# A change to a kernel

A Trainium2 kernel in raw Bass. Each change is traced through the code before it is run; then its result is given, and at the end why.

## The inputs

From the reference program:

~~~python
kernel_name = 'mk_flamingo_gated_d1_seqx_r8_82ab09'
~~~

The reference program's inputs, by name, type and shape:

~~~text
x: float32 [8, 128, 256]
ctx_2048: float32 [8, 128, 256]
g_xattn: float32 [1]
g_ffn: float32 [1]
L0_xattn_Wq: float32 [128, 128]
L0_xattn_bq: float32 [128]
L0_xattn_Wk: float32 [128, 128]
L0_xattn_bk: float32 [128]
L0_xattn_Wv: float32 [128, 128]
L0_xattn_bv: float32 [128]
L0_xattn_Wo: float32 [128, 128]
L0_xattn_bo: float32 [128]
L0_ffn_w_router: float32 [256, 32]
L0_ffn_corr_bias: float32 [32]
L0_ffn_gate_w: float32 [32, 256, 176]
L0_ffn_up_w: float32 [32, 256, 176]
L0_ffn_down_w: float32 [32, 176, 256]
L0_ffn_sh_gate_w: float32 [256, 352]
L0_ffn_sh_up_w: float32 [256, 352]
L0_ffn_sh_down_w: float32 [352, 256]
~~~

## The kernel

This version passes the check below. Parts that the changes do not touch are left out, as marked.

~~~python
from contextlib import ExitStack
import concourse.bass as bass
from concourse import mybir
F32 = mybir.dt.float32
F16 = mybir.dt.float16
I32 = mybir.dt.int32
U32 = mybir.dt.uint32
ALU = mybir.AluOpType
ACT = mybir.ActivationFunctionType
AXX = mybir.AxisListType.X
B, C, T = 8, 128, 256
NH, KC = 16, 8
NG, NJ = 4, 4
NE, M = 32, 176
MH = M // 2
KT = T // 128
GROUPS, TOPG, TOPK = 8, 4, 6
SCALE = float(KC) ** -0.5
# ... lines 19 to 25 stand in the diff
N = B * C
# ... lines 27 to 33 stand in the diff
WW = KT * 2 * 2 * M
WD = 2 * 2 * T
WX = WW + WD
TABLE_STEPS = 12
# ... lines 38 to 44 stand in the diff
         "B5", "NMT", "LG", "QS", "B6", "B7"]
POOL_TURNS = ["values", "weights0", "split", "context", "weights1", "weights2", "row", "weights3", "send0", "send1",
              "xT", "send2"]
# ... lines 48 to 54 left out
def build(nc, x, ctx_in, g_xattn, g_ffn, Wq, bq, Wk, bk, Wv, bv, Wo, bo, w_router, corr_bias,
          gate_w, up_w, down_w, sh_gate_w, sh_up_w, sh_down_w, out):
    with ExitStack() as stack:
        def sb(name, shape, dt=F32):
            return stack.enter_context(nc.sbuf_tensor(name, shape, dt))
        def sem(name):
            return stack.enter_context(nc.semaphore(name))
        ident = sb("ident", [128, 128])
        zeros = sb("zeros", [128, 128])
        ones = sb("ones", [128, NE])
# ... lines 65 to 71 left out
        tg = sb("tg", [128, 2])
        wr = sb("wr", [128, KT, NE])
        corr = sb("corr", [128, NE])
        xs = sb("xs", [128, B, T])
# ... lines 76 to 82 left out
        ctxb = sb("ctxb", [128, B + 1, T])
# ... lines 84 to 91 left out
        wide = sb("wide", [128, (2 * 2 * NJ * NG * T) // 2 + NP * NG * T])
# ... lines 93 to 96 left out
        vM = sb("vM", [128, 2, KT, NJ, 128])
        nmx = sb("nmx", [128, KT, NJ, NG, 32])
        Pb = wide[:, 2 * half_wide:].rearrange("p (n g t) -> p n g t", n=NP, g=NG)
        ring_w = wide[:, 0:WR * WX // 2].bitcast(F16)
        rD = sb("rD", [128, T])
        on = sb("on", [128, T])
# ... lines 103 to 108 left out
        s1 = sb("s1", [128, 1])
        xc = sb("xc", [128, T])
        xn2 = sb("xn2", [128, T])
# ... lines 112 to 118 stand in the diff
        tri16 = sb("tri16", [128, 128], F16)
# ... lines 120 to 131 stand in the diff
        filling = sb("filling", [128, PAY])
        tb = sb("tb", [128, 4, NE])
        over = sb("over", [128, NE, 8])
        cols = sb("cols", [128, 9])
        delta = sb("delta", [128, 2, NE])
        row_of = sb("row_of", [1, 128], I32)
        expert_of = sb("expert_of", [1, 128], I32)
# ... lines 139 to 146 stand in the diff
        sg = sb("sg", [128, 2, M])
# ... lines 148 to 154 stand in the diff
        bxT = sb("bxT", [128, 2, 2, KT, 128], F16)
        bsg = sb("bsg", [128, 2, M])
        bh = sb("bh", [128, 2, M])
        bhT = sb("bhT", [MH, 2, 2, 2, 128], F16)
        by = sb("by", [128, WB, T])
# ... lines 160 to 166 stand in the diff
            return ps[:, 2 * s:2 * s + 2, :].rearrange("p a b -> p (a b)")
        def od(par):
            return ps[:, 6 + par, :]
# ... lines 170 to 176 left out
        pool_setup = sem("pool_setup")
        pool_zeroed = sem("pool_zeroed")
        setup_done = sem("setup_done")
# ... lines 180 to 202 left out
        rt_step = sem("rt_step")
        w_in = [sem(f"w_in{i}") for i in range(RAW)]
# ... lines 205 to 214 left out
        y_done = sem("y_done")
        acc_done = sem("acc_done")
        fin_done = sem("fin_done")
        dp_step = sem("dp_step")
# ... lines 219 to 225 stand in the diff
        table_filled = sem("table_filled")
        table_ready = sem("table_ready")
        bx_in = [sem(f"bx_in{j}") for j in range(WB)]
# ... lines 229 to 231 left out
        bid_done = sem("bid_done")
# ... lines 233 to 235 left out
        bsilu_done = sem("bsilu_done")
        bh_done = sem("bh_done")
        bhT_filled = sem("bhT_filled")
# ... lines 239 to 251 stand in the diff
        block = stack.enter_context(nc.Block())
        def wait_filled(eng, job, n):
            eng.wait_ge(filled[slot(job)], use(job, n) + 1)
        def wait_emptied(eng, job, n):
            eng.wait_ge(emptied[slot(job)], use(job, n) + 1)
        def link(eng, semaphore, base, count):
            done = [0]
            def step(instruction):
                done[0] += 1
                assert done[0] <= count
                instruction.then_inc(semaphore, 1)
                eng.wait_ge(semaphore, base + done[0])
            return step
# ... lines 265 to 274 left out
        def blocks(eng, step, begin=lambda b, count: None):
            def steps(start, b, count):
                given = begin(b, count)
                for u in range(count):
                    step(b + u, (start + u) % WB, u, given)
            first = 2 * WB - 1
            rounds = (NB - (WB - 1) - first) // WB
            steps(0, 0, first)
            with eng.Fori(0, rounds) as t:
                steps(first, t * WB + first, WB)
            steps(first, first + WB * rounds, NB + 2 - first - WB * rounds)
        def entries(engine, row, b, count, top):
            return nc.values_load_multi_w_load_instructions(
                row[0:1, bass.ds(b, count)], engines=[engine], min_val=0, max_val=top,
                skip_runtime_bounds_check_because="the tables' entries are bounded by how they are made")[1]
        def since(b, k):
            return not isinstance(b, int) or b >= k
# ... lines 292 to 302 left out
        def _(sp):
            for i, w in enumerate((Wq, Wk, Wv, Wo)):
                sp.dma_start(wnat[:, i, :], w).then_inc(consts_in, 16)
            for i, v in enumerate((bq, bk, bv, bo)):
                sp.dma_start(bias[:, i:i + 1], v.rearrange("(p a) -> p a", a=1)).then_inc(consts_in, 16)
            sp.dma_start(ctxb[:, 0:B, :], ctx_in.rearrange("b p t -> p b t")).then_inc(ctx_in_s, 16)
            for i, v in enumerate((g_xattn, g_ffn)):
                sp.dma_start(gates[:, i:i + 1], v.partition_broadcast(128)).then_inc(consts_in, 16)
            sp.dma_start(wr[:, :, :], w_router.rearrange("(k p) e -> p k e", p=128)).then_inc(consts_in, 16)
            sp.dma_start(corr[:, :], corr_bias.partition_broadcast(128)).then_inc(consts_in, 16)
            def load_expert(par, gate, up, down):
                sp.dma_start(wraw[:, par, :, 0, :], gate.rearrange("(k p) m -> p k m", p=128)).then_inc(w_in[par], 16)
                sp.dma_start(wraw[:, par, :, 1, :], up.rearrange("(k p) m -> p k m", p=128)).then_inc(w_in[par], 16)
# ... lines 316 to 325 stand in the diff
                for i in range(4):
                    r = n * 4 + i
                    sp.wait_ge(w_lo, r * 2 + 2)
                    if kind < B - 1:
                        load_expert(i, gate_w[r + RAW], up_w[r + RAW], down_w[r + RAW])
                    elif i < 2:
                        half = slice(i * M, (i + 1) * M)
                        load_expert(i, sh_gate_w[:, half], sh_up_w[:, half], sh_down_w[half, :])
                    if kind > 0 or i > 0:
                        sp.wait_ge(stored, r * 16)
                    sp.dma_start(PACK[r], pk[:, i % 2, :]).then_inc(stored, 16)
            periods(sp, period)
            sp.wait_ge(stored, 16 * NE)
            sp.wait_ge(p_used, 8 * B)
            def fetch_expert(e, u):
                sp.dma_start(ring_w[:, WX * u:WX * u + WX], PACK[e]).then_inc(experts_in, 16)
            for e in range(WR):
# ... lines 343 to 348 stand in the diff
                    last_block = sp.value_load(blocks_to[0:1, bass.ds(t * WR + u, 1)], min_val=1, max_val=NB + 1)
# ... lines 350 to 363 stand in the diff
            sp.wait_ge(out_done, 16 * (B // 2))
        @block.gpsimd
        def _(pool):
            pool.sem_inc(send_tick, 1)
            pool.wait_ge(memsets, 1)
            nc.gpsimd.affine_select(out=ident[:, :], in_=zeros[:, :], compare_op=ALU.not_equal, fill=1.0, base=0,
                                    pattern=[[-1, 128]], channel_multiplier=1).then_inc(pool_setup, 1)
            nc.gpsimd.affine_select(out=ob[:, 0:NG], in_=zeros[:, 0:NG], compare_op=ALU.not_equal, fill=1.0,
                                    base=-ROW, pattern=[[-32, NG]], channel_multiplier=1).then_inc(pool_setup, 1)
            nc.gpsimd.affine_select(out=tri[:, :], in_=zeros[:, :], compare_op=ALU.is_ge, fill=1.0, base=0,
                                    pattern=[[-1, 128]], channel_multiplier=1).then_inc(pool_setup, 1)
            nc.gpsimd.iota(counting[:, 0:NE + 1], pattern=[[CAP, NE + 1]], base=1, channel_multiplier=0)\
                .then_inc(pool_setup, 1)
            nc.gpsimd.iota(counting[:, NE + 1:2 * NE + 2], pattern=[[CAP, NE + 1]], base=0, channel_multiplier=1)\
# ... lines 378 to 385 stand in the diff
                nc.gpsimd.tensor_tensor(qkl[:, :, :], qk32[:, :, :], qkh[:, :, :], ALU.subtract).then_inc(split_lo, 1)
            def mask_v(par):
                for s in range(KT):
                    for J in range(NJ):
                        cols = slice(KC * J, KC * J + KC)
                        nc.gpsimd.tensor_tensor(
                            vM[:, par, s, J, :].rearrange("p (g c) -> p g c", c=32)[:, :, cols],
                            v32[:, s, :].rearrange("p (g c) -> p g c", c=32)[:, :, cols],
                            zeros[:, :].rearrange("p (g c) -> p g c", c=32)[:, :, cols], ALU.add).then_inc(v_masked, 1)
            def place_ctx(b):
                nc.gpsimd.tensor_tensor(ctxv[:, 0:128], ctxb[:, b, 0:128], zeros[:, :], ALU.add).then_inc(ctx_placed, 1)
                nc.gpsimd.tensor_tensor(ctxv[:, 128:T], ctxb[:, b, 128:T], zeros[:, :], ALU.add).then_inc(ctx_placed, 1)
            pool.wait_ge(ctx_in_s, 16)
            place_ctx(0)
            for tile in (vM[:, :, :, :, :], q2M[:, :, :, :, :]):
                nc.gpsimd.memset(tile, 0.0).then_inc(pool_zeroed, 1)
# ... lines 402 to 408 stand in the diff
            pool.wait_ge(proj0_filled, 1)
            place_ctx(1)
            def low_weights(r, i):
# ... lines 412 to 414 left out
                nc.gpsimd.tensor_tensor(W[:, par, :, 1, :], wraw[:, i, :, :, :].rearrange("p k a m -> p k (a m)"),
                                        W[:, par, :, 0, :], ALU.subtract).then_inc(w_lo, 1)
                nc.gpsimd.tensor_tensor(D[:, par, :, 1, :], draw[:, i, :, :], D[:, par, :, 0, :], ALU.subtract)\
                    .then_inc(w_lo, 1)
# ... lines 419 to 431 stand in the diff
            def send(c, par, ks=range(TOPK)):
                if ks[0] == 0:
# ... lines 434 to 436 left out
                    nc.gpsimd.tensor_tensor(tick[:, 0:1], zeros[:, 0:1], zeros[:, 0:1], ALU.add).then_inc(send_tick, 1)
                for k in ks:
                    nc.gpsimd.indirect_dma_start(XS, bass.IndirectOffsetOnAxis(ap=place[:, par, k:k + 1], axis=0),
                                                 pay[:, par, :], None).then_inc(sent[par], 16)
            def period(kind, n):
                par = kind % 2
                for job in POOL_TURNS:
# ... lines 444 to 452 left out
                    elif job == "xT" and has(kind, "XT"):
                        c = n - 2
                        wait_emptied(pool, "XT", n)
                        nc.gpsimd.tensor_tensor(xT[:, c, :, 1, :], xT32[:, :, :], xT[:, c, :, 0, :], ALU.subtract)\
# ... lines 457 to 462 left out
                    elif job == "row" and has(kind, "WO"):
                        fill_row(n, par)
                    elif job[0:4] == "send" and has(kind, "RK"):
                        k = 2 * int(job[4])
# ... lines 467 to 491 stand in the diff
            act.wait_ge(consts_in, 16 * 12)
            act.activation(tg[:, :], gates[:, :], ACT.Tanh).then_inc(tanh_done, 1)
# ... lines 494 to 496 left out
            def evacuate_qkv(src, semaphore, each):
# ... lines 498 to 501 left out
                act.activation(v32[:, :, :], src[:, 512:768].rearrange("p (a b) -> p a b", a=KT), ACT.Copy)\
# ... lines 503 to 521 left out
            act.wait_ge(setup_done, 2)
# ... lines 523 to 528 left out
            def scale_weights(r, i, kind):
                act.wait_ge(w_in[i], (r - i) * (48 // RAW) + 48)
                act.activation(wraw[:, i, :, :, :], wraw[:, i, :, :, :], ACT.Copy, scale=WS).then_inc(w_scaled, 1)
                act.activation(draw[:, i, :, :], draw[:, i, :, :], ACT.Copy, scale=WS).then_inc(w_scaled, 1)
# ... lines 533 to 535 left out
                act.activation(D[:, i % 2, :, 0, :], draw[:, i, :, :], ACT.Copy).then_inc(d_hi, 1)
            def period(kind, n):
                par = kind % 2
                c = n - 2
                for job in TURNS:
# ... lines 541 to 575 left out
                    elif job == "LG":
                        wait_filled(act, job, n)
                        act.wait_ge(rt_step, ROUTE_STEPS * c)
                        act.activation(el[:, :], ring(job)[:, 0:NE], ACT.Exp, scale=-1.0).then_inc(emptied[slot(job)], 1)
            periods(act, period)
            def high(i, buf, fresh=False):
# ... lines 582 to 584 left out
                act.activation(hT[:, buf, 0, :, :], ps[0:MH, 2 + buf, 0:256].rearrange("p (c t) -> p c t", c=2),
                               ACT.Copy).then_inc(hT_hi, 1)
            for i in range(2 * B):
                buf = i % 2
# ... lines 589 to 591 left out
                act.activation(sg[:, buf, :], ps[:, buf, 0:M], ACT.Silu, scale=1.0 / WS).then_inc(silu_done, 1)
                if i >= 1:
                    high(i - 1, 1 - buf, i < 3)
# ... lines 595 to 601 stand in the diff
            def fetch(b, j, row):
                if since(b, WB):
                    act.wait_ge(bid_done, b - WB + 1)
                act.dma_start(bx[:, j, :], XS[bass.ds(row, 128)]).then_inc(bx_in[j], 16)
            def keep_xT(b, buf):
                if not until(b):
                    return
                loads = act.value_load(loads_of[0:1, bass.ds(b, 1)], min_val=16, max_val=16 * NE)
                act.wait_ge(experts_in, loads)
                act.wait_ge(bxT_filled, b + 1)
                if since(b, 2):
                    act.wait_ge(bgu_done, b - 1)
                act.activation(bxT[:, buf, :, :, :],
                               ps[:, 6 + buf, :].bitcast(F16)[:, 0:512].rearrange("p (a k t) -> p a k t", a=2, k=KT),
                               ACT.Copy).then_inc(bxT_done, 1)
            def begin(b, count):
                return entries(mybir.EngineType.Activation, row_of, b + WB - 1, count, SPARE)
            def step(b, j, u, rows):
                buf = j % 2
                keep_xT(b + 1, 1 - buf)
                if until(b):
                    act.wait_ge(bgu_done, b + 1)
                    if isinstance(b, int) and b >= 2:
                        act.wait_ge(bh_done, b - 1)
                    act.activation(bsg[:, buf, :], ps[:, buf, 0:M], ACT.Silu, scale=1.0 / WS).then_inc(bsilu_done, 1)
                if until(b + WB - 1):
                    fetch(b + WB - 1, (j + WB - 1) % WB, rows[u])
                if since(b, 1) and until(b - 1):
                    act.wait_ge(bhT_filled, b)
                    if since(b, 3):
# ... lines 632 to 641 stand in the diff
                fetch(b, b, first_rows[b])
            keep_xT(0, 0)
            blocks(act, step, begin)
        @block.tensor
        def _(pe):
# ... lines 647 to 651 left out
            pe.wait_ge(pool_setup, 1)
# ... lines 653 to 662 left out
            def stack_rows(dst, side, semaphore):
                for J in range(NJ):
                    cols = slice(T * J, T * J + T)
# ... lines 666 to 676 left out
            pe.wait_ge(setup_done, 2)
# ... lines 678 to 716 left out
            def rank(c, dst, semaphore):
                pe.wait_ge(rt_step, ROUTE_STEPS * (c + 1))
# ... lines 719 to 771 left out
            def gate_up(i, k, par, fresh):
                buf = k % 2
# ... lines 774 to 790 left out
            def down(i, buf, par, fresh):
                pe.wait_ge(hT_lo, i + 1)
                if not fresh:
                    pe.wait_ge(acc_done, i - 1 + B)
# ... lines 795 to 804 left out
            for i in range(2 * B + 2):
# ... lines 806 to 819 left out
                if i == TABLE_AT:
                    pe.wait_ge(tb_step, TABLE_STEPS)
# ... lines 822 to 825 left out
            def turn_x(b, j):
                if not until(b):
                    return
                buf = j % 2
                pe.wait_ge(bx_in[j], (b - j) * 4 + 16)
                for k in range(2 * KT):
                    part = slice(128 * k, 128 * k + 128)
# ... lines 833 to 837 left out
            def step(b, j, u, places):
                buf = j % 2
                place_2, place_0 = places[u], places[u + 2]
                turn_x(b + 1, (j + 1) % WB)
                if until(b):
                    pe.wait_ge(bxT_done, b + 1)
                    n = 0
                    for k in range(KT):
                        for a, w in ((0, 0), (0, 1), (1, 0)):
                            last = pe.matmul(ps[:, buf, 0:2 * M], bxT[:, buf, a, k, :],
                                             ring_w[:, bass.ds(place_0 + (2 * k + w) * 2 * M, 2 * M)],
                                             start=(n == 0), stop=(n == 5))
                            n += 1
                    last.then_inc(bgu_done, 1)
                if since(b, 1) and until(b - 1):
                    pe.wait_ge(bh_done, b)
                    for c in range(2):
                        last = pe.transpose(ps[0:MH, 3 - buf, 128 * c:128 * c + 128],
                                            bh[:, 1 - buf, MH * c:MH * c + MH], ident[:, :])
                    last.then_inc(bhT_filled, 1)
                if since(b, 2) and until(b - 2):
                    pe.wait_ge(bhT_done, b - 1)
                    n = 0
                    for c in range(2):
                        for a, w in ((0, 0), (0, 1), (1, 0)):
                            last = pe.matmul(ps[:, 4 + buf, 0:T], bhT[:, buf, a, c, :],
                                             ring_w[0:MH, bass.ds(place_2 + (WW + (2 * c + w) * T), T)],
                                             start=(n == 0), stop=(n == 5))
                            n += 1
                    last.then_inc(by_filled, 1)
            pe.wait_ge(acc_done, 3 * B)
# ... lines 869 to 873 left out
        def _(dve):
            dve.memset(zeros[:, :], 0.0).then_inc(memsets, 1)
            for tile in (nmx[:, :, :, :, :], pick[:, :, :, :, :, :], onesM[:, :, :]):
                dve.memset(tile, 0.0).then_inc(memsets, 1)
            dve.memset(filling[:, :], 0.0).then_inc(memsets, 1)
            dve.memset(ctxb[:, B, :], 0.0).then_inc(memsets, 1)
            dve.memset(ones[:, :], 1.0).then_inc(memsets, 1)
            dve.memset(ones16[:, :], 1.0).then_inc(memsets, 1)
            dve.memset(pk[64:128, :, WW:WX], 0.0).then_inc(memsets, 1)
# ... lines 883 to 885 left out
            dve.memset(delta[:, 0, 0:NE - 1], float(WX)).then_inc(memsets, 1)
            by_slot = delta[:, 0, :].rearrange("p (a b) -> p a b", b=WR)
            dve.wait_ge(memsets, 12)
            dve.memset(by_slot[:, 0:NE // WR - 1, WR - 1], -float(WX * (WR - 1))).then_inc(memsets, 1)
            dve.memset(delta[:, 1, 0:NE - 1], 1.0).then_inc(memsets, 1)
            dve.memset(emsum[:, :], 0.0).then_inc(dp_step, 1)
# ... lines 892 to 903 stand in the diff
                for r in rows:
                    for J in range(NJ):
                        dve.tensor_copy(pick[:, which, J, :, r, :], by_group[:, J, :, :])
            dve.tensor_reduce(onesrow[:, :], ob[:, 0:NG], AXX, ALU.max).then_inc(setup_done, 1)
            dve.wait_ge(setup_done, 2)
            dve.wait_ge(x_in, 16)
            for b in range(B):
                dve.bn_stats(st[:, b, :], xs[:, b, :]).then_inc(ln1, 1)
# ... lines 912 to 937 left out
            for k in range(B):
                dve.memset(acc[:, k, :], 0.0).then_inc(acc_done, 1)
# ... lines 940 to 949 left out
            def stack_maxima(n, par, kind):
# ... lines 951 to 953 left out
                dve.tensor_tensor(q2S[:, :, :], ring("NMT").rearrange("p (j t) -> p j t", j=NJ), qS[:, par, :, :],
                                  ALU.add).then_inc(emptied[slot("NMT")], 1)
# ... lines 956 to 969 left out
            def residual(n):
# ... lines 971 to 976 left out
                step(dve.scalar_tensor_tensor(out=xs[:, c, :], in0=wo_t[:, :], scalar=1.0, in1=xs[:, c, :],
                                              op0=ALU.mult, op1=ALU.add, accum_out=st2[:, 0:1]))
                step(dve.tensor_scalar(mv2[:, 0:1], st2[:, 0:1], 1.0 / T, None, ALU.mult))
                step(dve.tensor_scalar(xc[:, :], xs[:, c, :], mv2[:, 0:1], None, ALU.subtract))
                step(dve.scalar_tensor_tensor(out=wo_t[:, :], in0=xc[:, :], scalar=1.0, in1=xc[:, :], op0=ALU.mult,
                                              op1=ALU.mult, accum_out=st2[:, 1:2]))
                step(dve.tensor_scalar(ve2[:, :], st2[:, 1:2], 1.0 / T, EPS, ALU.mult, ALU.add))
            def norm_x1(n, kind):
                c = n - 2
                if kind > 2:
                    wait_filled(dve, "XT", n - 1)
                dve.wait_ge(pay_step, 3 * c)
                step = link(dve, rs_step, (RSQRT_STEPS + 1) * c, RSQRT_STEPS + 1)
# ... lines 990 to 996 stand in the diff
                q = row(2).rearrange("p (g q) -> p g q", q=NQ)
                pair = q.rearrange("p g (a b) -> p g a b", b=2)
                hi, lo = row(3, 16), row(4, 16)
                hv, lv = hi.rearrange("p (g a) -> p g a", a=2), lo.rearrange("p (g a) -> p g a", a=2)
                def best(values, width, count, r):
                    dve.tensor_copy(row(r + 1, 8), values[:, 0:8])
                    step(dve.max(row(r, 8), values))
                    kth = row(r, 8)[:, count - 1:count]
                    step(dve.tensor_scalar(row(r + 1, width), values, kth, None, ALU.is_gt))
                    step(dve.tensor_reduce(row(r + 2, 1), row(r + 1, width), AXX, ALU.add))
                    step(dve.tensor_scalar(row(r + 3, width), values, kth, None, ALU.is_equal))
                    step(dve.tensor_tensor_scan(row(r + 4, width), ones[:, 0:width], row(r + 3, width), row(r + 2, 1),
# ... lines 1009 to 1019 left out
                elif part == 1:
                    step(dve.tensor_tensor(row(5, 8), hv[:, :, 0], hv[:, :, 1], ALU.max))
                    step(dve.tensor_tensor(row(6, 8), hv[:, :, 0], hv[:, :, 1], ALU.min))
                    step(dve.tensor_tensor(row(7, 8), lv[:, :, 0], lv[:, :, 1], ALU.max))
                    step(dve.tensor_tensor(row(8, 8), row(6, 8), row(7, 8), ALU.max))
                    step(dve.tensor_tensor(row(9, 8), row(5, 8), row(8, 8), ALU.add))
                    gm = best(row(9, 8), 8, TOPG, 10)
                    gmb = gm.unsqueeze(2).to_broadcast([128, GROUPS, NQ])
                    step(dve.tensor_tensor(row(16).rearrange("p (g q) -> p g q", q=NQ), q, gmb, ALU.mult))
                    step(dve.tensor_scalar(row(9, 8), gm, -1.0, 3.0e38, ALU.add, ALU.mult))
                    step(dve.tensor_tensor(row(17).rearrange("p (g q) -> p g q", q=NQ),
                                           row(16).rearrange("p (g q) -> p g q", q=NQ),
                                           row(9, 8).unsqueeze(2).to_broadcast([128, GROUPS, NQ]), ALU.add))
# ... lines 1033 to 1040 stand in the diff
                step(dve.tensor_tensor(dp[:, 1, :], dp[:, 0, :], em16[:, :], ALU.mult))
                dve.tensor_copy(dp[:, 2, 8:16], dp[:, 1, 0:8])
                step(dve.max(dp[:, 2, 0:8], dp[:, 1, :]))
                step(dve.tensor_scalar(place[:, par, :], dp[:, 2, 0:TOPK], -1.0, None, ALU.add))
                step(dve.tensor_tensor(emsum[:, :], emsum[:, :], em16[:, :], ALU.add))
            def high_weights(r, i, kind):
# ... lines 1047 to 1050 left out
                dve.tensor_copy(W[:, par, :, 0, :], wraw[:, i, :, :, :].rearrange("p k a m -> p k (a m)"))\
# ... lines 1052 to 1094 left out
            def low(i, buf):
                dve.wait_ge(hT_hi, i + 1)
                dve.tensor_tensor(hT[:, buf, 1, :, :], ps[0:MH, 2 + buf, 0:256].rearrange("p (c t) -> p c t", c=2),
                                  hT[:, buf, 0, :, :], ALU.subtract).then_inc(hT_lo, 1)
            def add(i):
                k = i % B
                dve.wait_ge(y_done, i + 1)
                dve.wait_ge(acc_done, i + 1)
                dve.scalar_tensor_tensor(out=acc[:, k, :], in0=ps[:, 4 + i % 2, 0:T], scalar=1.0 / WS, in1=acc[:, k, :],
                                         op0=ALU.mult, op1=ALU.add).then_inc(acc_done, 1)
            def make_table():
                dve.wait_ge(counts_filled, 1)
                n_e = od(1)[:, 0:NE]
                step = link(dve, tb_step, 0, TABLE_STEPS)
                step(dve.tensor_tensor(pad_place[:, 0:NE], n_e, pad_row[:, 0:NE], ALU.add))
                step(dve.tensor_tensor(over[:, :, :], n_e.unsqueeze(2).to_broadcast([128, NE, 8]), full, ALU.is_gt))
                step(dve.tensor_reduce(tb[:, 0, :], over[:, :, :], AXX, ALU.add))
                step(dve.tensor_tensor_scan(tb[:, 1, :], ones[:, 0:NE], tb[:, 0, :], zeros[:, 0:1], ALU.mult, ALU.add))
                b = number[:, 0:1]
                step(dve.scalar_tensor_tensor(out=tb[:, 2, :], in0=tb[:, 1, :], scalar=b, in1=ones[:, 0:NE],
                                              op0=ALU.is_le, op1=ALU.mult, accum_out=cols[:, 0:1]))
                step(dve.scalar_tensor_tensor(out=tb[:, 3, :], in0=tb[:, 1, :], scalar=b, in1=tb[:, 0, :],
                                              op0=ALU.is_le, op1=ALU.mult, accum_out=cols[:, 1:2]))
                step(dve.tensor_tensor(cols[:, 2:3], b, cols[:, 1:2], ALU.subtract))
                step(dve.tensor_scalar(cols[:, 3:4], cols[:, 2:3], 128.0, None, ALU.mult))
                step(dve.scalar_tensor_tensor(out=cols[:, 4:5], in0=cols[:, 0:1], scalar=float(CAP), in1=cols[:, 3:4],
                                              op0=ALU.mult, op1=ALU.add))
                step(dve.tensor_scalar(cols[:, 6:7], cols[:, 4:5], float(SPARE), None, ALU.min))
                for k in range(2):
# ... lines 1124 to 1130 stand in the diff
                    if i >= 2:
                        dve.wait_ge(hT_filled, i - 1)
                    dve.scalar_tensor_tensor(out=h[:, i % 2, :], in0=ps[:, i % 2, M:2 * M], scalar=1.0 / WS,
                                             in1=sg[:, i % 2, :], op0=ALU.mult, op1=ALU.mult).then_inc(h_done, 1)
                if 1 <= i <= 2 * B:
                    low(i - 1, (i - 1) % 2)
                if i >= 3:
                    add(i - 3)
                if i == RANK_AT:
                    dve.wait_ge(rank7_filled, 1)
                    dve.tensor_tensor(dp[:, 0, :], od(0)[:, 0:NE], first_row, ALU.add).then_inc(rank7_read, 1)
# ... lines 1142 to 1145 left out
                if i == TABLE_AT:
                    dve.wait_ge(table_filled, 1)
                    row, weights, expert = (od(0)[0:1, 128 * k:128 * k + 128] for k in range(3))
                    dve.tensor_scalar(loads_of[:, :], expert, 1.0, 16.0, ALU.add, ALU.mult)
                    dve.tensor_copy(row_of[:, :], row)
                    dve.tensor_copy(place_of[:, 2:130], weights)
                    dve.tensor_copy(expert_of[:, :], expert).then_inc(table_ready, 1)
            for b in range(B):
                dve.wait_ge(acc_done, 2 * B + b + 1)
                dve.scalar_tensor_tensor(out=xs[:, b, :], in0=acc[:, b, :], scalar=tg[:, 1:2], in1=xs[:, b, :],
                                         op0=ALU.mult, op1=ALU.add).then_inc(fin_done, 1)
            def begin(b, count):
                return entries(mybir.EngineType.DVE, expert_of, b, count, NE - 1)
            def step(b, j, u, experts):
                buf = j % 2
# ... lines 1161 to 1171 stand in the diff
                                      bhT[:, 1 - buf, 0, :, :], ALU.subtract).then_inc(bhT_done, 1)
                if since(b, 2) and until(b - 2):
                    dve.wait_ge(by_filled, b)
                    dve.tensor_scalar(by[:, (j - 2) % WB, :], ps[:, 4 + buf, 0:T], 1.0 / WS, None, ALU.mult)\
# ... lines 1176 to 1189 stand in the diff
        "L0_xattn_Wv", "L0_xattn_bv", "L0_xattn_Wo", "L0_xattn_bo", "L0_ffn_w_router", "L0_ffn_corr_bias",
        "L0_ffn_gate_w", "L0_ffn_up_w", "L0_ffn_down_w", "L0_ffn_sh_gate_w", "L0_ffn_sh_up_w", "L0_ffn_sh_down_w"]
_OUT = (8, 128, 256)
# ... lines 1193 to 1205 left out
~~~

## The check

Each version is built for the chip and then run in the instruction-level simulator with its race detector on. The run must end, and the outputs must be finite and agree with the reference within bounds. A version can fail by a data race, a semaphore race, a deadlock, NaN or inf, wrong values, a read of memory that it has not written, or a refusal by the build. The simulator fills memory that was never written with NaN and refuses most reads of bytes that still belong to an earlier tile. The race detector takes semaphore waits and drains, with what follows from them, as order. Queue order serves between TensorE's matmuls and transposes, except in the row-tile case below; on another engine it does not order a compute instruction's write after an earlier compute instruction's read, whatever the distance. It also counts as data races, when nothing orders them, two engines on one PSUM bank and 32-partition quadrant, reads included; two matmuls from different row tiles of one tiling mode into one bank and quadrant; and two Pool instructions in which different Q7 cores both read or both write the same 16 partitions, the cores being counted from each operand's start partition. A wait on an engine's compute instruction covers its earlier compute instructions. Most reads of SBUF or PSUM bytes last written under another tensor's name are refused, padding included.

## Change 1, to the kernel above

~~~diff
--- before.py
+++ after.py
@@ -19,7 +19,7 @@
 EPS = 1e-5
 WS = 64.0
 ROW = 3 * KC
-ROUTE_STEPS = 29
+ROUTE_STEPS = 30
 RSQRT_STEPS = 11
 RSQRT_C = -2.0 ** 13
 DISPATCH_STEPS = 4
@@ -27,7 +27,8 @@
 CAP = N + 128
 SPARE = NE * CAP
 NB = (N * TOPK + NE * 127) // 128
-PAY = T + 1 + NE
+PAY = T + 2 * NE
+DUMP = TOPK * N
 RAW = 4
 WB = 4
 WR = 8
@@ -38,7 +39,7 @@
 PACK_AT = ["PROJ", "B2", "A5", "B5"]
 RANK_AT, COUNT_AT, TABLE_AT = 0, 2, 5
 PADS_AT = 4
-POOL_PADS = NE - (2 * B - PADS_AT)
+SP_PADS = NE - (2 * B - PADS_AT)
 RING = 3
 NP = 4
 TURNS = ["A0", "A1", "A2", "WO", "PROJ", "B0", "A3", "B1", "A4", "B2", "XT", "A5", "B3", "KS", "A6", "B4", "A7", "RK",
@@ -112,7 +113,8 @@
         pay = sb("pay", [128, 2, PAY])
         pay16 = [pay[:, i, 0:T].bitcast(F16) for i in range(2)]
         xT32 = sb("xT32", [128, KT, 128])
-        xT = sb("xT", [128, B, KT, 2, 128], F16)
+        xT_room = sb("xT", [128, B * KT * 128])
+        xT = xT_room[:, :].bitcast(F16).rearrange("p (b k a t) -> p b k a t", b=B, k=KT, a=2)
         el = sb("el", [128, NE])
         rt = sb("rt", [128, 24, NE])
         tri = sb("tri", [128, 128])
@@ -120,12 +122,14 @@
         ones16 = sb("ones16", [128, 128], F16)
         em16 = sb("em16", [128, NE], F16)
         emsum = sb("emsum", [128, NE], F16)
-        counting = sb("counting", [128, 2 * (NE + 1) + (B + 1) + 8 * NE], I32)
-        counts = sb("counts", [128, 2 * (NE + 1) + (B + 1) + 8 * NE])
+        counting = sb("counting", [128, 2 * (NE + 1) + (B + 1) + 8 * NE + B + 1], I32)
+        counts = sb("counts", [128, 2 * (NE + 1) + (B + 1) + 8 * NE + B + 1])
         first_row = counts[:, 0:NE]
         pad_row = counts[:, NE + 1:2 * NE + 2]
         number = counts[:, 2 * NE + 2:2 * NE + 3 + B]
-        full = counts[:, 2 * NE + 3 + B:].rearrange("p (e k) -> p e k", k=8)
+        full = counts[:, 2 * NE + 3 + B:10 * NE + 3 + B].rearrange("p (e k) -> p e k", k=8)
+        first_slot = counts[:, 10 * NE + 3 + B:10 * NE + 4 + 2 * B]
+        slot_base = sb("slot_base", [128, 2])
         dp = sb("dp", [128, 3, NE])
         place = sb("place", [128, 2, TOPK], U32)
         pad_place = sb("pad_place", [128, NE], U32)
@@ -139,8 +143,9 @@
         loads_of = sb("loads_of", [1, 128], I32)
         place_of = sb("place_of", [1, 2 + 128], I32)
         blocks_to = sb("blocks_to", [1, NE], I32)
-        wraw = sb("wraw", [128, RAW, KT, 2, M])
-        draw = sb("draw", [MH, RAW, 2, T])
+        raw = sb("raw", [128, RAW * (KT * 2 * M + 2 * T)])
+        wraw = raw[:, 0:RAW * KT * 2 * M].rearrange("p (i k a m) -> p i k a m", i=RAW, k=KT, a=2)
+        draw = raw[0:MH, RAW * KT * 2 * M:].rearrange("p (i c n) -> p i c n", i=RAW, c=2)
         pk = sb("pk", [128, 2, WX], F16)
         W = pk[:, :, 0:WW].rearrange("p b (k a m) -> p b k a m", k=KT, a=2)
         D = pk[0:MH, :, WW:WX].rearrange("p b (c a n) -> p b c a n", c=2, a=2)
@@ -148,7 +153,11 @@
         h = sb("h", [128, 2, M])
         hT = sb("hT", [MH, 2, 2, 2, 128], F16)
         acc = sb("acc", [128, B, T])
-        acc1 = vM[:, :, :, :, :].rearrange("p a b c d -> p (a b c d)").rearrange("p (b t) -> p b t", b=B)
+        six = TOPK * T
+        parts = [raw[:, six * i:six * (i + 1)] for i in range(3)]
+        parts += [acc[:, :, :].rearrange("p b t -> p (b t)")[:, 0:six],
+                  vM[:, :, :, :, :].rearrange("p a b c d -> p (a b c d)")[:, 0:six], xT_room[:, 0:six],
+                  wide[:, WR * WX // 2:WR * WX // 2 + six], ctxb[:, :, :].rearrange("p b t -> p (b t)")[:, 0:six]]
         bx = sb("bx", [128, WB, PAY])
         bid = sb("bid", [128, WB], U32)
         ident16 = sb("ident16", [128, 128], F16)
@@ -160,7 +169,7 @@
         tick = sb("tick", [128, 2])
         XS = nc.dram_tensor("rows_by_expert", (SPARE + 128, PAY), F32).ap()
         PACK = nc.dram_tensor("split_weights", (NE, 128, WX), F16).ap()
-        SUM = [nc.dram_tensor(f"routed_sum{i}", (N + 128, T), F32).ap() for i in range(2)]
+        PICKED = nc.dram_tensor("picked_rows", (DUMP + 128, T), F32).ap()
         ps = stack.enter_context(nc.psum_tensor("ps", [128, 8, 512], F32))
         def ring(job):
             s = slot(job)
@@ -219,7 +228,6 @@
         sent = [sem("sent0"), sem("sent1")]
         pads_sent = sem("pads_sent")
         more_pads_sent = sem("more_pads_sent")
-        zeroed = sem("zeroed")
         rank7_filled = sem("rank7_filled")
         counts_filled = sem("counts_filled")
         tb_step = sem("tb_step")
@@ -239,13 +247,12 @@
         bhT_done = sem("bhT_done")
         by_filled = sem("by_filled")
         by_done = sem("by_done")
-        added = [sem("added0"), sem("added1")]
-        odd_sum_in = sem("odd_sum_in")
-        even_sum_in = [sem("even_sum_in0"), sem("even_sum_in1")]
+        placed = [sem(f"placed{j}") for j in range(WB)]
+        part_in = [sem(f"part_in{b}") for b in range(B)]
         tail_sum = sem("tail_sum")
         pay_step = sem("pay_step")
         send_tick = sem("send_tick")
-        add_tick = sem("add_tick")
+        place_tick = sem("place_tick")
         rank7_read = sem("rank7_read")
         out_ready = sem("out_ready")
         out_done = sem("out_done")
@@ -316,10 +323,6 @@
                 sp.dma_start(draw[:, par, :, :], down.rearrange("(c p) n -> p c n", p=MH)).then_inc(w_in[par], 16)
             for e in range(RAW):
                 load_expert(e, gate_w[e], up_w[e], down_w[e])
-            sp.wait_ge(acc_done, B)
-            for total in SUM:
-                sp.dma_start(total[0:N].rearrange("(b p) t -> p b t", p=128), acc[:, :, :]).then_inc(zeroed, 16)
-            sp.dma_start(SUM[1][N:N + 128], acc[:, 0, :]).then_inc(zeroed, 16)
             def period(kind, n):
                 if kind >= B:
                     return
@@ -343,6 +346,10 @@
                 if e >= 1:
                     sp.wait_ge(experts_in, 16 * e)
                 fetch_expert(e, e)
+            sp.wait_ge(tb_step, 1)
+            for e in range(0, SP_PADS, 4):
+                for i, row in enumerate(entries(mybir.EngineType.SP, pad_place, e, 4, SPARE)):
+                    sp.dma_start(XS[bass.ds(row, 128)], filling[:, :]).then_inc(pads_sent, 16)
             sp.wait_ge(table_ready, 1)
             with sp.Fori(0, NE // WR - 1) as t:
                 for u in range(WR):
@@ -350,14 +357,11 @@
                     sp.wait_ge(experts_in, t * (16 * WR) + 16 * (u + WR))
                     sp.wait_ge(by_filled, last_block)
                     fetch_expert(t * WR + (WR + u), u)
-            half = B // 2
-            sp.wait_ge(added[1], 16 * (NB // 2))
-            sp.dma_start(acc1[:, :, :], SUM[1][0:N].rearrange("(b p) t -> p b t", p=128)).then_inc(odd_sum_in, 16)
-            sp.wait_ge(added[0], 16 * ((NB + 1) // 2))
-            for i in range(2):
-                sp.dma_start(acc[:, half * i:half * i + half, :],
-                             SUM[0][128 * half * i:128 * half * (i + 1)].rearrange("(b p) t -> p b t", p=128))\
-                  .then_inc(even_sum_in[i], 16)
+            for j in range(WB):
+                sp.wait_ge(placed[j], 16 * ((NB - j + WB - 1) // WB))
+            for b in range(B):
+                sp.dma_start(parts[b], PICKED[TOPK * 128 * b:TOPK * 128 * (b + 1)].rearrange("(p k) t -> p (k t)", k=TOPK))\
+                  .then_inc(part_in[b], 16)
             for b in range(0, B, 2):
                 sp.wait_ge(out_ready, b + 2)
                 sp.dma_start(out[b:b + 2].rearrange("b p t -> p b t"), xs[:, b:b + 2, :]).then_inc(out_done, 16)
@@ -378,8 +382,12 @@
                 .then_inc(pool_setup, 1)
             nc.gpsimd.iota(counting[:, 2 * NE + 2:2 * NE + 3 + B], pattern=[[128, B + 1]], base=0, channel_multiplier=1)\
                 .then_inc(pool_setup, 1)
-            nc.gpsimd.iota(counting[:, 2 * NE + 3 + B:], pattern=[[0, NE], [128, 8]], base=0, channel_multiplier=0)\
-                .then_inc(pool_setup, 1)
+            nc.gpsimd.iota(counting[:, 2 * NE + 3 + B:10 * NE + 3 + B], pattern=[[0, NE], [128, 8]], base=0,
+                           channel_multiplier=0).then_inc(pool_setup, 1)
+            nc.gpsimd.iota(counting[:, 10 * NE + 3 + B:10 * NE + 3 + 2 * B], pattern=[[TOPK * 128, B]], base=-1,
+                           channel_multiplier=TOPK).then_inc(pool_setup, 1)
+            nc.gpsimd.iota(counting[:, 10 * NE + 3 + 2 * B:10 * NE + 4 + 2 * B], pattern=[[0, 1]], base=DUMP,
+                           channel_multiplier=1).then_inc(pool_setup, 1)
             nc.gpsimd.memset(kM[:, :, :, :, :], 0.0).then_inc(pool_zeroed, 1)
             def split_low(p):
                 pool.wait_ge(split_hi, p + 1)
@@ -402,7 +410,6 @@
             pool.wait_ge(setup_done, 2)
             pool.wait_ge(pool_zeroed, 3)
             nc.gpsimd.dma_start(XS[SPARE:SPARE + 128], filling[:, :]).then_inc(sent[0], 16)
-            nc.gpsimd.dma_start(SUM[0][N:N + 128, 0:T], filling[:, 0:T]).then_inc(sent[1], 16)
             pool.wait_ge(qkv0_ready, 3)
             split_low(0)
             mask_v(0)
@@ -419,13 +426,13 @@
             def fill_row(n, par):
                 c = n - 2
                 if not isinstance(n, int) or n > 3:
-                    pool.wait_ge(sent[par], (c - par) * (8 * TOPK) + 16)
+                    pool.wait_ge(sent[par], (c - par) * (8 * TOPK) + (16 if par == 0 else 0))
                 pool.wait_ge(rs_step, (RSQRT_STEPS + 1) * (c + 1))
                 no = zeros[:, :].unsqueeze(1).to_broadcast([128, KT, 128])
                 high, low = (pay16[par][:, T * i:T * i + T].rearrange("p (k t) -> p k t", k=KT) for i in range(2))
                 x = xn2[:, :].rearrange("p (k t) -> p k t", k=KT)
                 nc.gpsimd.tensor_tensor(high, x, no, ALU.add).then_inc(pay_step, 1)
-                nc.gpsimd.tensor_tensor(pay[:, par, T:T + 1], number[:, bass.ds(c, 1)], zeros[:, 0:1], ALU.add)\
+                nc.gpsimd.tensor_tensor(slot_base[:, par:par + 1], first_slot[:, bass.ds(c, 1)], zeros[:, 0:1], ALU.add)\
                     .then_inc(pay_step, 1)
                 pool.wait_ge(pay_step, 3 * c + 2)
                 nc.gpsimd.tensor_tensor(low, x, high, ALU.subtract).then_inc(pay_step, 1)
@@ -467,25 +474,16 @@
                         send(n - 3, 1 - par, range(k, k + 2))
             periods(pool, period)
             send(B - 1, (B - 1) % 2)
-            pool.wait_ge(tb_step, 1)
-            for e in range(POOL_PADS):
-                nc.gpsimd.indirect_dma_start(XS, bass.IndirectOffsetOnAxis(ap=pad_place[:, e:e + 1], axis=0),
-                                             filling[:, :], None).then_inc(pads_sent, 16)
-            def add_block(b, j, u, given):
+            def place_block(b, j, u, given):
                 if not until(b):
                     return
-                buf = j % 2
                 pool.wait_ge(by_done, b + 1)
                 pool.wait_ge(bid_done, b + 1)
-                if since(b, 2):
-                    pool.wait_ge(added[buf], (b - buf) * 8)
-                pool.wait_ge(add_tick, b)
-                nc.gpsimd.tensor_tensor(tick[:, 1:2], zeros[:, 0:1], zeros[:, 0:1], ALU.add).then_inc(add_tick, 1)
-                nc.gpsimd.indirect_dma_start(SUM[buf], bass.IndirectOffsetOnAxis(ap=bid[:, j:j + 1], axis=0),
-                                             by[:, j, :], None, compute_op=ALU.add).then_inc(added[buf], 16)
-            pool.wait_ge(zeroed, 16 * 3)
-            pool.wait_ge(sent[1], 16)
-            blocks(pool, add_block)
+                pool.wait_ge(place_tick, b)
+                nc.gpsimd.tensor_tensor(tick[:, 1:2], zeros[:, 0:1], zeros[:, 0:1], ALU.add).then_inc(place_tick, 1)
+                nc.gpsimd.indirect_dma_start(PICKED, bass.IndirectOffsetOnAxis(ap=bid[:, j:j + 1], axis=0),
+                                             by[:, j, :], None).then_inc(placed[j], 16)
+            blocks(pool, place_block)
         @block.scalar
         def _(act):
             act.dma_start(xs[:, :, :], x.rearrange("b p t -> p b t")).then_inc(x_in, 16)
@@ -595,7 +593,7 @@
                 if i == PADS_AT:
                     act.wait_ge(tb_step, 1)
                 if i >= PADS_AT:
-                    e = POOL_PADS + i - PADS_AT
+                    e = SP_PADS + i - PADS_AT
                     row, = entries(mybir.EngineType.Activation, pad_place, e, 1, SPARE)
                     act.dma_start(XS[bass.ds(row, 128)], filling[:, :]).then_inc(more_pads_sent, 16)
             high(2 * B - 1, 1)
@@ -632,10 +630,10 @@
                         act.wait_ge(by_filled, b - 1)
                     act.activation(bhT[:, 1 - buf, 0, :, :], ps[0:MH, 3 - buf, 0:256].rearrange("p (c t) -> p c t", c=2),
                                    ACT.Copy).then_inc(bhT_hi, 1)
-            for par in range(2):
-                act.wait_ge(sent[par], 16 * TOPK * B // 2 + 16)
-            act.wait_ge(pads_sent, 16 * POOL_PADS)
-            act.wait_ge(more_pads_sent, 16 * (NE - POOL_PADS))
+            act.wait_ge(sent[0], 16 * TOPK * B // 2 + 16)
+            act.wait_ge(sent[1], 16 * TOPK * B // 2)
+            act.wait_ge(pads_sent, 16 * SP_PADS)
+            act.wait_ge(more_pads_sent, 16 * (NE - SP_PADS))
             act.wait_ge(table_ready, 1)
             first_rows = entries(mybir.EngineType.Activation, row_of, 0, WB - 1, SPARE)
             for b in range(WB - 1):
@@ -892,12 +890,12 @@
             dve.wait_ge(memsets, 14)
             for J in range(NJ):
                 dve.memset(onesM[:, J, :].rearrange("p (g c) -> p g c", c=32)[:, :, KC * J:KC * J + KC], 1.0)
-            dve.wait_ge(pool_setup, 7)
+            dve.wait_ge(pool_setup, 9)
             dve.tensor_copy(tri16[:, :], tri[:, :])
             dve.tensor_copy(ident16[:, :], ident[:, :])
             dve.tensor_copy(counts[:, :], counting[:, :]).then_inc(setup_done, 1)
             dve.wait_ge(setup_done, 1)
-            dve.tensor_copy(filling[:, T:T + 1], number[:, B:B + 1])
+            dve.tensor_copy(filling[:, T + NE:PAY], first_slot[:, B:B + 1].to_broadcast([128, NE]))
             dve.memset(full[:, :, 0], -1.0)
             by_group = ident[:, :].rearrange("p (g j c) -> p j g c", g=NG, j=NJ)
             for which, rows in enumerate(((0, 1), (2,), (0, 2), (1,))):
@@ -990,7 +988,7 @@
                 inverse_root(step, ve2[:, :], (s0[:, :], s1[:, :]))
                 step(dve.tensor_scalar(xn2[:, :], xc[:, :], s0[:, 0:1], 1.0 / RSQRT_C, ALU.mult, ALU.mult))
             def route(part, c, par):
-                step = link(dve, rt_step, c * ROUTE_STEPS + (0, 5, 20)[part], (5, 15, 9)[part])
+                step = link(dve, rt_step, c * ROUTE_STEPS + (0, 5, 20)[part], (5, 15, 10)[part])
                 NQ = NE // GROUPS
                 def row(i, w=NE):
                     return rt[:, i, 0:w]
@@ -1033,8 +1031,10 @@
                 else:
                     em = best(row(17), NE, TOPK, 18)
                     dve.wait_ge(pay_step, 3 * c + 3)
-                    step(dve.scalar_tensor_tensor(out=pay[:, par, T + 1:PAY], in0=em, scalar=1.0 / WS, in1=row(1),
+                    step(dve.scalar_tensor_tensor(out=pay[:, par, T:T + NE], in0=em, scalar=1.0 / WS, in1=row(1),
                                                   op0=ALU.mult, op1=ALU.mult))
+                    step(dve.tensor_tensor_scan(pay[:, par, T + NE:PAY], ones[:, 0:NE], em, slot_base[:, par:par + 1],
+                                                ALU.mult, ALU.add))
                     step(dve.tensor_copy(em16[:, :], em))
             def dispatch(c, par):
                 step = link(dve, dp_step, DISPATCH_STEPS * c + 1, DISPATCH_STEPS)
@@ -1124,7 +1124,6 @@
                     step(dve.scalar_tensor_tensor(out=tb[:, 2, :], in0=tb[:, 1, :], scalar=b, in1=delta[:, k, :],
                                                   op0=ALU.is_le, op1=ALU.mult, accum_out=cols[:, 7 + k:8 + k]))
                 dve.tensor_scalar(blocks_to[:, :], tb[0:1, 1, :], 1.0, None, ALU.add)
-            dve.wait_ge(zeroed, 16 * 3)
             for i in range(2 * B + 3):
                 if i < 2 * B:
                     dve.wait_ge(silu_done, i + 1)
@@ -1161,11 +1160,11 @@
                 if until(b):
                     dve.wait_ge(bsilu_done, b + 1)
                     dve.scalar_tensor_tensor(out=bh[:, buf, :], in0=ps[:, buf, M:2 * M],
-                                             scalar=bx[:, j, bass.ds(experts[u] + (T + 1), 1)], in1=bsg[:, buf, :],
+                                             scalar=bx[:, j, bass.ds(experts[u] + T, 1)], in1=bsg[:, buf, :],
                                              op0=ALU.mult, op1=ALU.mult).then_inc(bh_done, 1)
                     if since(b, WB):
-                        dve.wait_ge(added[buf], (b - buf) * 8 - 16)
-                    dve.tensor_copy(bid[:, j:j + 1], bx[:, j, T:T + 1]).then_inc(bid_done, 1)
+                        dve.wait_ge(placed[j], (b - j) * (16 // WB))
+                    dve.tensor_copy(bid[:, j:j + 1], bx[:, j, bass.ds(experts[u] + (T + NE), 1)]).then_inc(bid_done, 1)
                 if since(b, 1) and until(b - 1):
                     dve.wait_ge(bhT_hi, b)
                     dve.tensor_tensor(bhT[:, 1 - buf, 1, :, :], ps[0:MH, 3 - buf, 0:256].rearrange("p (c t) -> p c t", c=2),
@@ -1176,14 +1175,14 @@
                        .then_inc(by_done, 1)
             dve.wait_ge(fin_done, B)
             blocks(dve, step, begin)
-            dve.wait_ge(odd_sum_in, 16)
             for b in range(B):
-                dve.scalar_tensor_tensor(out=xs[:, b, :], in0=acc1[:, b, :], scalar=tg[:, 1:2], in1=xs[:, b, :],
-                                         op0=ALU.mult, op1=ALU.add).then_inc(tail_sum, 1)
-            for b in range(B):
-                dve.wait_ge(even_sum_in[b // (B // 2)], 16)
-                dve.wait_ge(tail_sum, b + 1)
-                dve.scalar_tensor_tensor(out=xs[:, b, :], in0=acc[:, b, :], scalar=tg[:, 1:2], in1=xs[:, b, :],
+                picked = parts[b]
+                dve.wait_ge(part_in[b], 16)
+                step = link(dve, tail_sum, 3 * b, 3)
+                step(dve.tensor_tensor(picked[:, 0:3 * T], picked[:, 0:3 * T], picked[:, 3 * T:6 * T], ALU.add))
+                step(dve.tensor_tensor(picked[:, 0:T], picked[:, 0:T], picked[:, T:2 * T], ALU.add))
+                step(dve.tensor_tensor(picked[:, 0:T], picked[:, 0:T], picked[:, 2 * T:3 * T], ALU.add))
+                dve.scalar_tensor_tensor(out=xs[:, b, :], in0=picked[:, 0:T], scalar=tg[:, 1:2], in1=xs[:, b, :],
                                          op0=ALU.mult, op1=ALU.add).then_inc(out_ready, 1)
     return nc
 _INS = ["x", "ctx_2048", "g_xattn", "g_ffn", "L0_xattn_Wq", "L0_xattn_bq", "L0_xattn_Wk", "L0_xattn_bk",
~~~

### Trace

1. Hunks in order.
- `ROUTE_STEPS` 29→30; `PAY` = 256+64 = 320; `DUMP` = 6·1024 = 6144; `POOL_PADS` renamed `SP_PADS` = 32-12 = 20.
- `xT` becomes an F16 view of `xT_room`; `counting`/`counts` grow by 9 columns; new `first_slot`, `slot_base`.
- `wraw` and `draw` become views of `raw`; `acc1` is replaced by eight `parts`; `SUM` by DRAM `PICKED`.
- Semaphores: `zeroed`, `added` and the sum loads go; `placed[4]`, `part_in[8]`, `place_tick` come.
- SP: zeroing dropped, 20 pad DMAs added, tail loads changed.
- Pool: two iotas added, the `SUM` fill dropped, `fill_row` changed, `add_block` → `place_block`.
- ACT: pad index and final waits.
- DVE: setup, `route`, `bid`, tail sum.

2. Step counts. Part 1 of `route` prints five steps, `best`, and three more, in a budget of 15, so `best` takes 7. Part 2 is now 7+3 = 10, and its base 20 ends at 30. `rank` waits for `ROUTE_STEPS * (c + 1)`, which covers `em16`. Consistent.

3. Columns. 2·33+9+256 = 331 was the old width, and 10·32+3+8 = 331 is the start of `first_slot`; it ends at 340, the new width. `full` is 75:331. Iota increments: three affine selects, three earlier iotas, then three more make 9, matching `dve.wait_ge(pool_setup, 9)`. Every column is written before the copy to `counts`.

4. Slot values. `first_slot[p, c]` = 768c + 6p - 1. The scan computes state·1 + em from that start, so the first chosen expert gets 768c+6p and the sixth 768c+6p+5. For c=7, p=127 the last is 6143. Every row below 6144 gets one writer if six experts are chosen; the tie handling in `best` is partly left out, but is unchanged. The tail view `(p k) t -> p (k t)` starts at 768b and matches.

5. Is `slot_base[par]` overwritten while DVE still needs it? For c=2 Pool waits for `sent[0]` ≥ 112: the initial 16 plus six sends of c=0. For c=3 it waits for `sent[1]` ≥ 96, six sends of c=1, now without the removed fill's 16. Those sends follow `place`, computed from `em16` after the scan. DVE reads after `pay_step` 3c+3, beyond Pool's second increment. The final waits are 400 and 384, as issued. Closed.

6. Payload. `pay` columns 0:256 come from Pool, 256:288 from the weights and 288:320 from the scan. `filling` is zero, then columns 288:320 get DUMP+p. The dynamic read tops out at 31+288 = 319. `setup_done` 2 follows the copy, before Pool sends `filling`. Nothing is unwritten.

7. SP pads. Loads are at e = 0,4,8,12,16, four each: 20 DMAs. ACT does e = 20..31. ACT waits for 320 and 192, all of them. Could SP block? Before the pads it fetches eight experts, then waits for `tb_step`, raised by DVE in the shared-expert stage, whose weights are already loaded. Nothing there needs a later SP instruction. No cycle.

8. `parts` bounds. `raw` has 2816+2048 = 4864 columns and three parts need 4608. `wide` has 12288; the part occupies 9728..11264, above `ring_w`. `acc`, `vM` and `xT_room` have 2048, `ctxb` 2304; each part needs 1536. The tensor names stay the same. The earlier users of these bytes finish before the block phase: the shared-expert chain and `fin_done` precede DVE's `blocks`, and all `placed` waits follow `by_done`. SP itself waits for `p_used` and `w_lo`. Closed.

9. `placed` totals. NB = 10208//128 = 79. SP's waits count 20, 20, 20, 19 DMAs, summing to 79. `blocks` runs b=0..6, then 17 rounds from 7, then 75..80; slot = b mod 4 throughout. At b=4 DVE waits for `placed[0]` ≥ 16; at b=75, j=3, it waits for 288, eighteen completions. Block b-4's `by` is done at step b-2, so there is no deadlock. The next increment on a slot comes only after that wait, so no semaphore race. `by[(j-2)%4]` at step b replaces block b-6, waited for at step b-2.

10. Do two placements touch the same DRAM row? Real slots are unique. Padding is not: every `filling` row p carries DUMP+p, whichever expert or block it sits in. An expert's pads begin again at p=0, so the last blocks of two experts with partial blocks both name DUMP+0. A block of the spare region `XS[SPARE:SPARE+128]` names all of DUMP..DUMP+127.

11. Can two such blocks be in flight together? Take b=76 and b=77 as spare blocks, which arise when the used block count leaves several of the 79 over. NB is the maximum with every expert's remainder costing 127 rows; ordinary counts leave blocks spare. Block 76 waits for `by_done` 77, `bid_done` 77 and `place_tick` 76, then issues the DMA incrementing `placed[0]`. Block 77 waits for `by_done` 78, `bid_done` 78 and `place_tick` 77. That tick is raised by a Pool `tensor_tensor` issued before block 76's DMA, so it says nothing of the DMA. `bid_done` 78 implies the placements only through block 73. No wait covers block 76's data.

12. Does queue order help? The Trainium skill's DMA page says that two DMAs through the same engine are not ordered, a later one may finish first, and the ordering an author has is the completion semaphore. The old code had that: `pool.wait_ge(added[buf], (b - buf) * 8)` ordered b after b-2 on each `SUM`, each with its own dump rows. The replacement drops that wait and puts every placement into one tensor, where nothing orders b after b-1. Both writes hold zeros, since pad weights are zero, so no value changes; the overlap of two writes remains.

13. Would the detector see it? The passing code leaves the two sends of a `send` call unordered into `XS`, and runs Pool sends beside ACT pads. Those rows are disjoint, so a detector using actual rows accepts them. One counting an indirect destination as the whole tensor would not, and one skipping indirect destinations would miss this fault. The printed lines do not decide between actual rows and skipping.

14. Tail. `part_in[b]` is separate for each load. Three linked DVE adds use `tail_sum` 3b..3b+3, then `out_ready` feeds SP. The slices 0:768 and 768:1536 do not overlap; then 256-wide sums add all six. `PICKED` is fully written in the rows read, and DUMP rows are never read. Values agree with the old sum.

15. Space growth is about 1 KiB per partition and the total cannot be formed from the printed lines.

16. Weighing: counts, addresses, slot reuse and numerical results close. The remaining fault is the write-after-write on the DUMP rows of `PICKED` between neighbouring padded or spare blocks, ordered by no wait. The forecast is a data race, tempered by the doubt whether the detector resolves indirect rows.

Verdict before the run: it fails with a data race (chance of passing: 45 in 100).

### Result

The version failed with a data race.

~~~text
RaceCondition: Single-core race (core 0)
WRITE(picked_rows) without proper synchronization with prior op WRITE(picked_rows) that updates placed2 to 48, but this WRITE only waited on placed2 >= 32. Both are SDMA packets (numbered per (queue, engine) ring, over the whole run, in the order their producers registered them): prior is packet #59 on SWDGE queue 0 (qPoolDynamic) engine 4; current is packet #60 on SWDGE queue 0 (qPoolDynamic) engine 0: different SDMA engines of one queue, and nothing but a waited semaphore orders packets across engines. Remedy: wait the earlier DMA's semaphore before issuing the later one, or keep every packe [cut]
Prior Instruction I-1408 :  PL DMACopy out=[dt.float32@picked_rows_set:[[256, 6272], [1, 256]]] in=[dt.float32@by_set+512:[[1024, 128], [1, 256]], dt.uint32@bid_set+2:[[4, 128], [1, 1]], R[Pool_last_index_1406]] queue=qPoolDynamic mode=Copy oob_is_err=True cce_op=AluOpType.bypass single_packet=False ant_dge_precooked=False  update:S[placed2]+=16
Current Instruction I-1381 :  PL DMACopy out=[dt.float32@picked_rows_set:[[256, 6272], [1, 256]]] in=[dt.float32@by_set+768:[[1024, 128], [1, 256]], dt.uint32@bid_set+3:[[4, 128], [1, 1]], R[Pool_last_index_1379]] queue=qPoolDynamic mode=Copy oob_is_err=True cce_op=AluOpType.bypass single_packet=False ant_dge_precooked=False  update:S[placed3]+=16
~~~

## Trying a fix

Steps 10 and 11 found this. `placed2` 48 is block 10's placement, I-1408; I-1381, on `placed3`, waited only for 32, block 6's. Both write `picked_rows`. The message's remedy is cut. Each placement must wait for its predecessor's full increment, which covers partial and spare blocks alike.

~~~diff
--- before.py
+++ after.py
@@ -480,4 +480,7 @@
                 pool.wait_ge(by_done, b + 1)
                 pool.wait_ge(bid_done, b + 1)
+                if since(b, 1):
+                    prior = (j - 1) % WB
+                    pool.wait_ge(placed[prior], (b - 1 - prior) * (16 // WB) + 16)
                 pool.wait_ge(place_tick, b)
                 nc.gpsimd.tensor_tensor(tick[:, 1:2], zeros[:, 0:1], zeros[:, 0:1], ALU.add).then_inc(place_tick, 1)
~~~

Block 11 now waits for `placed[2]` at 48, block 4 for `placed[3]` at 16, and so by induction every earlier placement has landed. The next increment of the awaited semaphore is issued by Pool after the wait, so no semaphore race arises, and no placement depends on a later one, so no deadlock. The remaining risk is a fault hidden in the tail loads or in the reused bytes behind `parts`; that is small against the closed write overlap. Chance of passing: 85 in 100.

The patched version passed the check.

The pass confirms that ordering the placements closes the race, with no second fault behind it; the patched version was not run on a chip. It adds more order than needed: disjoint blocks wait as well, so one placement is in flight at a time, where the kernel before the change allowed two. "Each placement must wait for its predecessor's full increment" is too strong: dump rows of their own for each expert and each spare block would also separate the writes.

## Why change 1 failed

The deciding rule stands in the message and on the Trainium skill's DMA page: packets on different SDMA engines of one queue are ordered by a waited semaphore, not by the queue. The kernel before the change waited on `added[buf]` and alternated two `SUM` tensors, each with its own dump rows, so two placements in flight never shared a destination.

On a chip no output would suffer: padding has zero weights, and the tail loads read only rows below 6144. Only the checker objects.

The trace in hindsight. Steps 10 to 12 decided it, and they hold. Step 11 took spare blocks 76 and 77 as its example; the pair caught, blocks 10 and 11, is the partial-block case that step 10 had named, since at least 48 blocks are in use and neither of these is a spare one. Step 13's doubt is settled: the check does not skip indirect writes, and it does not take each as a write of the whole tensor either, since the indirect sends of one `send` call into `XS` pass with no wait between them in the printed loop. Step 2 inferred the length of `best` from its budget, as part of it is left out; step 8's earlier users of `wide` and `vM` rest partly on left-out lines.

To carry over. When accumulating scatters with a wait between them become plain scatters on several slots, check whether any entries of blocks in flight together, padding included, share a destination row, even one that is never read. A tick raised by an instruction before the DMA does not order the DMA.
